# A change to a kernel

A Trainium2 kernel in Tile for eight cores. Each change is traced through the code before it is run; then its result is given, and at the end why.

## The reference

~~~python
import numpy as np
import jax
import jax.numpy as jnp
def _softmax(x, axis=-1):
    return jax.nn.softmax(x, axis=axis)
def _gelu(x):
    return jax.nn.gelu(x, approximate=True)
def _silu(x):
    return jax.nn.silu(x)
def _sigmoid(x):
    return jax.nn.sigmoid(x)
def _layernorm(x, axis=-1, eps=1e-05):
    m = jnp.mean(x, axis=axis, keepdims=True)
    v = jnp.var(x, axis=axis, keepdims=True)
    return (x - m) / jnp.sqrt(v + eps)
def _scatter_add(tgt, idx, src, axis=0):
    return tgt.at[idx].add(src)
def _segment_sum(src, seg, n):
    return jax.ops.segment_sum(src, seg, n)
kernel_name = 'mk_adaln_d1_jaxref_r4_bd6188'
def setup_float32(seed: int=0):
    np.random.seed(seed)
    _w = jnp.asarray
    def _L0_attn_setup():
        import jax, jax.numpy as jnp
        import numpy as np
        D_MODEL = 256
        N_HEADS = 16
        SEQ_LEN = 512
        BATCH = 4
        D_HEAD = D_MODEL // N_HEADS
        key = jax.random.key(0)
        ks = jax.random.split(key, 5)
        s = 1.0 / np.sqrt(D_MODEL)
        x = jax.random.normal(ks[0], (BATCH, SEQ_LEN, D_MODEL), dtype=jnp.float32)
        W_qkv = jax.random.uniform(ks[1], (3 * D_MODEL, D_MODEL), jnp.float32, -s, s)
        b_qkv = jax.random.uniform(ks[2], (3 * D_MODEL,), jnp.float32, -s, s)
        W_o = jax.random.uniform(ks[3], (D_MODEL, D_MODEL), jnp.float32, -s, s)
        b_o = jax.random.uniform(ks[4], (D_MODEL,), jnp.float32, -s, s)
        return {'x': x, 'W_qkv': W_qkv, 'b_qkv': b_qkv, 'W_o': W_o, 'b_o': b_o}
    _L0_attn_in = _L0_attn_setup()
    def _L0_ffn_setup():
        import jax, jax.numpy as jnp
        import numpy as np
        D_MODEL, D_FF, N_EXPERTS, TOP_K = (256, 512, 8, 2)
        B, S = (2, 512)
        key = jax.random.key(0)
        k1, k2, k3, k4 = jax.random.split(key, 4)
        scale = 0.02
        return {'x': jax.random.normal(k1, (B, S, D_MODEL), dtype=jnp.float32), 'gate_w': jax.random.normal(k2, (D_MODEL, N_EXPERTS), dtype=jnp.float32) * scale, 'w1': jax.random.normal(k3, (N_EXPERTS, D_MODEL, D_FF), dtype=jnp.float32) * scale, 'w2': jax.random.normal(k4, (N_EXPERTS, D_FF, D_MODEL), dtype=jnp.float32) * scale}
    _L0_ffn_in = _L0_ffn_setup()
    _L0_c = _w((lambda *s: np.random.randn(*s).astype(np.float32) * 0.05)(4, 256))
    _L0_wmod = _w((lambda *s: np.random.randn(*s).astype(np.float32) * 0.05)(256, 6 * 256) * 256 ** (-0.5))
    _d = {'L0_attn_x': _L0_attn_in['x'], 'L0_attn_W_qkv': _L0_attn_in['W_qkv'], 'L0_attn_b_qkv': _L0_attn_in['b_qkv'], 'L0_attn_W_o': _L0_attn_in['W_o'], 'L0_attn_b_o': _L0_attn_in['b_o'], 'L0_ffn_gate_w': _L0_ffn_in['gate_w'], 'L0_ffn_w1': _L0_ffn_in['w1'], 'L0_ffn_w2': _L0_ffn_in['w2'], 'L0_c': _L0_c, 'L0_wmod': _L0_wmod}
    _x0 = _d['L0_attn_x']
    _d['L0_attn_x'] = jax.random.normal(jax.random.fold_in(jax.random.key(0), 1), (4, 1024, 256), dtype=_x0.dtype)
    del _x0
    return _d
def reference_float32(L0_attn_x, L0_attn_W_qkv, L0_attn_b_qkv, L0_attn_W_o, L0_attn_b_o, L0_ffn_gate_w, L0_ffn_w1, L0_ffn_w2, L0_c, L0_wmod):
    def _L0_attn_ref(x, W_qkv, b_qkv, W_o, b_o):
        import jax, jax.numpy as jnp
        import numpy as np
        D_MODEL = 256
        N_HEADS = 16
        SEQ_LEN = 512
        BATCH = 4
        D_HEAD = D_MODEL // N_HEADS
        b, t, d = x.shape
        qkv = x @ W_qkv.T + b_qkv
        qkv = qkv.reshape(b, t, 3, N_HEADS, D_HEAD)
        Q, K, V = jnp.moveaxis(qkv, 2, 0)
        Q = Q.transpose(0, 2, 1, 3)
        K = K.transpose(0, 2, 1, 3)
        V = V.transpose(0, 2, 1, 3)
        scores = jnp.einsum('bhqd,bhkd->bhqk', Q, K) / np.sqrt(D_HEAD)
        causal = jnp.triu(jnp.full((t, t), -jnp.inf, dtype=scores.dtype), k=1)
        attn = jax.nn.softmax(scores + causal, axis=-1)
        O = jnp.einsum('bhqk,bhkd->bhqd', attn, V)
        O = O.transpose(0, 2, 1, 3).reshape(b, t, d)
        return O @ W_o.T + b_o
    def _L0_ffn_ref(x, gate_w, w1, w2):
        import jax, jax.numpy as jnp
        import numpy as np
        D_MODEL, D_FF, N_EXPERTS, TOP_K = (256, 512, 8, 2)
        B, S = (2, 512)
        router_logits = jnp.einsum('bsd,de->bse', x, gate_w)
        top_logits, top_idx = jax.lax.top_k(router_logits, TOP_K)
        top_w = jax.nn.softmax(top_logits, axis=-1)
        combine = jnp.sum(jax.nn.one_hot(top_idx, N_EXPERTS, dtype=x.dtype) * top_w[..., None], axis=-2)
        h = jax.nn.silu(jnp.einsum('bsd,edf->ebsf', x, w1))
        y = jnp.einsum('ebsf,efd->ebsd', h, w2)
        out = jnp.einsum('ebsd,bse->bsd', y, combine)
        return out
    x = L0_attn_x
    mod = (_silu(L0_c) @ L0_wmod).reshape(L0_c.shape[0], 6, 1, -1)
    sa, ca, ga, sb, cb, gb = (mod[:, 0], mod[:, 1], mod[:, 2], mod[:, 3], mod[:, 4], mod[:, 5])
    ga = (2 * (ga >= 0) - 1) * jnp.maximum(jnp.abs(ga), 0.25)
    gb = (2 * (gb >= 0) - 1) * jnp.maximum(jnp.abs(gb), 0.25)
    h = _layernorm(x, axis=-1) * (1 + ca) + sa
    x = x + ga * _L0_attn_ref(h, L0_attn_W_qkv, L0_attn_b_qkv, L0_attn_W_o, L0_attn_b_o)
    h = _layernorm(x, axis=-1) * (1 + cb) + sb
    x = x + gb * _L0_ffn_ref(h, L0_ffn_gate_w, L0_ffn_w1, L0_ffn_w2)
    return x
_drawn_inputs = setup_float32
def setup_float32(seed=0):
    import zlib
    import numpy as np
    out = dict(_drawn_inputs(seed))
    spreads = {}
    factors = {'L0_attn_W_qkv': 7.467,
     'L0_attn_b_qkv': 8.0,
     'L0_attn_W_o': 5.903,
     'L0_attn_b_o': 21.513,
     'L0_ffn_gate_w': 4.912,
     'L0_ffn_w1': 4.274,
     'L0_ffn_w2': 4.233,
     'L0_c': 3.062,
     'L0_wmod': 3.011}
    for name, (base, spread) in spreads.items():
        noise = np.random.default_rng([zlib.crc32(name.encode()), seed]).standard_normal(out[name].shape)
        drawn = base * np.exp(spread * noise) if base else spread * noise
        out[name] = jnp.asarray(drawn.astype(out[name].dtype))
    for name, factor in factors.items():
        out[name] = (out[name] * factor).astype(out[name].dtype)
    return out
def setup_inputs():
    return {k: jnp.asarray(v).astype(jnp.bfloat16) for k, v in setup_float32(0).items()}
def reference(**inputs):
    out = reference_float32(**{k: v.astype(jnp.float32) for k, v in inputs.items()})
    return jax.tree.map(lambda v: v.astype(jnp.bfloat16), out)
~~~

## The kernel

This version passes the check below.

~~~python
from contextlib import ExitStack
import ml_dtypes
import numpy as np
from concourse import bass, mybir
FP = mybir.dt.float32
BF = mybir.dt.bfloat16
HF = mybir.dt.float16
ALU = mybir.AluOpType
ACTF = mybir.ActivationFunctionType
AX = mybir.AxisListType
NEG = -1e30
ORDER = (1, 3, 2, 0)
RANKS = {}
MANUAL = set()
def input_shard_spec():
    return {
        "L0_attn_x": (("core_a", "core_b"), None, None),
        "L0_c": (("core_a", "core_b"), None),
    }
def _tables():
    bf = ml_dtypes.bfloat16
    ident = np.eye(128, dtype=np.float32)
    c = np.arange(64)
    tri = np.where(c[:, None] <= c[None, :], 0.0, NEG).astype(np.float32)
    mask = np.zeros((128, 64), np.float32)
    mask[:64] = tri
    maskq = np.zeros((128, 2, 64), np.float32)
    maskq[:64, 0] = tri.T
    maskq[64:, 1] = tri.T
    ktab = np.zeros((128, 1024), np.float32)
    qtab = np.zeros((2, 128, 512), np.float32)
    ki, kr = np.arange(1024) // 128, (np.arange(1024) % 128) // 64
    qi = np.arange(512) // 64
    for a in range(4):
        for i in range(8):
            ktab[32 * a + 17 + i] = np.where((ki == i) & (kr == 1), 1024.0, 0.0)
            for p in range(2):
                qtab[p, 32 * a + 17 + i] = np.where((i > qi) | ((i == qi) & (p == 0)), -57344.0, 0.0)
            if i:
                ktab[32 * a + 24 + i] = np.where((ki == i) & (kr == 0), 1024.0, 0.0)
                qtab[:, 32 * a + 24 + i] = np.where(i > qi, -57344.0, 0.0)
    perm = np.zeros((2, 128, 128), np.float32)
    for p in range(2):
        for n in range(128):
            perm[p, (n % 64) + 64 * (p if n < 64 else 1 - p), n] = 1.0
    ktab[0] = 1.0
    qtab[:, 0] = 1.0
    qtab[:, 1:] *= 0.25
    idq = np.zeros((128, 2, 4, 128), np.float32)
    idq[:] = ident[:, None, None, :]
    idq[0] = 0.0
    idq[0, 1, :, 16::32] = 1.0
    return [t.astype(bf) for t in (ident, mask, maskq, ktab, qtab, idq)] + [ident.astype(np.float16), perm.astype(np.float16), ident]
class Plan:
    def __init__(self, slots, ranks):
        self.tasks = []
        self.ranks = ranks
        self.names = []
        self.free = dict(slots)
    def add(self, eng, dur, fn, deps=(), prio=5.0, acq=None, rel=None, lat=0.0, kind=None, grp=None, name=None):
        self.names.append(name)
        self.tasks.append((eng, dur, fn, tuple(d for d in deps if d is not None), self.ranks.get(name, prio), acq, rel, lat, kind, grp))
        return len(self.tasks) - 1
    def run(self, emit=True):
        SEM, SWITCH = 0.15, 1.3
        n = len(self.tasks)
        free = dict(self.free)
        end = [None] * n
        engines = sorted({t[0] for t in self.tasks})
        busy = {e: 0.0 for e in engines}
        todo = {e: sorted((i for i in range(n) if self.tasks[i][0] == e), key=lambda i: (self.tasks[i][4], i)) for e in engines}
        releases = []
        order = []
        table, hold, ups, otile = "E", None, None, None
        silus, nups = {}, {}
        t = 0.0
        while any(todo.values()):
            for r in [r for r in releases if r[0] <= t + 1e-9]:
                free[r[1]] += 1
                releases.remove(r)
            moved = False
            for e in engines:
                if busy[e] > t + 1e-9:
                    continue
                for i in todo[e]:
                    _, dur, _, deps, _, acq, rel, lat, kind, grp = self.tasks[i]
                    if any(end[d] is None or end[d] + (SEM if self.tasks[d][0] != e else 0.05) > t + 1e-9 for d in deps):
                        continue
                    if acq == "o" and otile == grp:
                        acq = None
                    if acq is not None and free[acq] <= 0:
                        continue
                    if kind == "S" and hold not in (None, grp) or kind == "E" and hold is not None:
                        continue
                    if kind == "up" and ups not in (None, grp) or kind == "score" and ups is not None:
                        continue
                    if kind in ("E", "S") and table != kind:
                        dur += SWITCH
                        table = kind
                    if kind == "S":
                        silus[grp] = silus.get(grp, 0) + 1
                        hold = grp if silus[grp] < 4 else None
                    if kind == "up":
                        nups[grp] = nups.get(grp, 0) + 1
                        ups = grp if nups[grp] < 4 else None
                    if acq is not None:
                        free[acq] -= 1
                        if acq == "o":
                            otile = grp
                    busy[e] = t + dur
                    end[i] = t + dur + lat
                    if rel is not None:
                        releases.append((t + dur + SEM, rel))
                    todo[e].remove(i)
                    order.append(i)
                    moved = True
                    break
            if not moved:
                nxt = [b for b in busy.values() if b > t + 1e-9] + [r[0] for r in releases if r[0] > t + 1e-9]
                nxt += [x + d for x in end if x is not None for d in (0.05, SEM) if x + d > t + 1e-9]
                assert nxt, "plan is stuck"
                t = min(nxt)
        if emit:
            for i in order:
                self.tasks[i][2]()
        return max(end), order, end
def kernel(tc, ins, outs):
    nc = tc.nc
    out = outs[0]
    x = ins["L0_attn_x"]
    c = ins["L0_c"]
    wqkv = ins["L0_attn_W_qkv"]
    bqkv = ins["L0_attn_b_qkv"]
    wo = ins["L0_attn_W_o"]
    bo = ins["L0_attn_b_o"]
    gw = ins["L0_ffn_gate_w"]
    w1 = ins["L0_ffn_w1"]
    w2 = ins["L0_ffn_w2"]
    wmod = ins["L0_wmod"]
    names = ("tid", "tmask", "tmaskq", "tktab", "tqtab", "tidq", "tidh", "tperm", "tidf")
    t_id, t_mask, t_maskq, t_ktab, t_qtab, t_idq, t_idh, t_perm, t_idf = [nc.inline_tensor(a, name=n) for a, n in zip(_tables(), names)]
    with ExitStack() as st:
        cp = st.enter_context(tc.sbuf_pool(name="const", bufs=1))
        wk = st.enter_context(tc.sbuf_pool(name="work", bufs=4))
        ps_s = st.enter_context(tc.psum_pool(name="ps_s", bufs=2))
        ps_o = st.enter_context(tc.psum_pool(name="ps_o", bufs=1))
        ps_m = st.enter_context(tc.psum_pool(name="ps_m", bufs=2))
        ps_c = st.enter_context(tc.psum_pool(name="ps_c", bufs=1))
        def bank(name, shape=(128, 512), dt=FP):
            return ps_m.tile(list(shape), dt, name=name, tag="m")
        def chain(name, shape=(128, 512), dt=FP):
            return ps_c.tile(list(shape), dt, name=name, tag="c")
        def big(name, shape=(128, 2, 512), dt=FP):
            return ps_s.tile(list(shape), dt, name=name, tag="s")
        xn = cp.tile([128, 8, 256], BF, name="xn")
        xv = x[0].rearrange("(t p) d -> p t d", p=128)
        wmods = cp.tile([128, 2, 1536], BF, name="wmods")
        wmv = wmod.rearrange("(k p) n -> p k n", p=128)
        wqn = cp.tile([128, 6, 256], BF, name="wqn")
        crow = cp.tile([1, 256], BF, name="crow")
        identb = cp.tile([128, 128], BF, name="identb")
        idq = cp.tile([128, 2, 4, 128], BF, name="idq")
        brow = cp.tile([1, 1024], BF, name="brow")
        permh = cp.tile([128, 128], HF, name="permh")
        qtab = cp.tile([128, 512], BF, name="qtab")
        ktab = cp.tile([128, 1024], BF, name="ktab")
        maskb = cp.tile([128, 64], BF, name="maskb")
        maskq = cp.tile([128, 2, 64], BF, name="maskq")
        identh = cp.tile([128, 128], HF, name="identh")
        won = cp.tile([128, 2, 256], BF, name="won")
        identf = cp.tile([128, 128], FP, name="identf")
        gwb = cp.tile([128, 2, 8], BF, name="gwb")
        xo = cp.tile([128, 4, 256], BF, name="xo")
        zer = cp.tile([128, 512], BF, name="zer")
        ones = cp.tile([1, 128], BF, name="ones")
        neghalf = cp.tile([128, 8], FP, name="neghalf")
        wT = cp.tile([128, 2, 2, 16, 32], BF, name="wT")
        wvT = cp.tile([128, 2, 256], BF, name="wvT")
        vv = cp.tile([128, 8, 16, 17], HF, name="vv")
        QTz = cp.tile([128, 4, 4, 4, 128], HF, name="QTz")
        def manual(engines=None):
            return tc.manual_schedule() if engines is None else tc.manual_schedule(engines=engines)
        pro = ExitStack()
        pro.enter_context(manual())
        nc.sync.dma_start(out=crow[:], in_=c[:, :])
        nc.scalar.dma_start(out=xn[:, 0:4, :], in_=xv[:, 0:4, :])
        nc.scalar.dma_start(out=wqn[:], in_=wqkv.rearrange("(o p) d -> p o d", p=128))
        nc.sync.dma_start(out=identb[:], in_=t_id[:, :])
        par = nc.sync.partition_id() % 2
        nc.scalar.dma_start(out=wmods[:, :, 0:512], in_=wmv[:, :, 0:512])
        nc.scalar.dma_start(out=xn[:, 4:8, :], in_=xv[:, 4:8, :])
        nc.sync.dma_start(out=permh[:], in_=t_perm[bass.ds(par, 1), :, :].rearrange("o p c -> (o p) c"))
        nc.sync.dma_start(out=brow[:, 0:768], in_=bqkv[:].unsqueeze(0))
        nc.sync.dma_start(out=idq[:], in_=t_idq[:, :, :, :])
        nc.sync.dma_start(out=ktab[:], in_=t_ktab[:, :])
        nc.sync.dma_start(out=qtab[:], in_=t_qtab[bass.ds(par, 1), :, :].rearrange("o p c -> (o p) c"))
        nc.sync.dma_start(out=maskq[:], in_=t_maskq[:, :, :])
        nc.sync.dma_start(out=identh[:], in_=t_idh[:, :])
        nc.sync.dma_start(out=maskb[:], in_=t_mask[:, :])
        nc.sync.dma_start(out=wmods[:, :, 512:1536], in_=wmv[:, :, 512:1536])
        nc.sync.dma_start(out=won[:], in_=wo.rearrange("(o p) d -> p o d", p=128))
        nc.sync.dma_start(out=brow[:, 768:1024], in_=bo[:].unsqueeze(0))
        nc.sync.dma_start(out=identf[:], in_=t_idf[:, :])
        nc.sync.dma_start(out=gwb[:], in_=gw.rearrange("(k p) n -> p k n", p=128))
        xov = x[0].rearrange("(j s r c) d -> r s c j d", j=4, s=2, r=2, c=64)[bass.ds(par, 1)]
        for h in range(2):
            nc.sync.dma_start(out=xo[64 * h:64 * h + 64, :, :], in_=xov[:, h].rearrange("o c j d -> (o c) j d"))
        w1s = cp.tile([128, 8, 2, 512], BF, name="w1s")
        w2s = cp.tile([128, 8, 4, 256], BF, name="w2s")
        def load_experts():
            for e in range(8):
                nc.sync.dma_start(out=w1s[:, e], in_=w1[e].rearrange("(k p) n -> p k n", p=128))
                nc.sync.dma_start(out=w2s[:, e], in_=w2[e].rearrange("(k p) n -> p k n", p=128))
        nc.vector.memset(zer[:], 0.0)
        nc.vector.memset(ones[:], 1.0)
        nc.vector.memset(QTz[:, :, 0:2, :, :], 0.0)
        nc.gpsimd.memset(neghalf[:], -0.5)
        nc.gpsimd.memset(wT[:], 0.0)
        junk = chain("junk")
        def warm(n, w=512):
            for _ in range(n):
                nc.tensor.matmul(junk[:, 0:w], lhsT=zer[:, 0:128], rhs=zer[:, 0:w], start=True, stop=True, skip_group_check=True)
        warm(7)
        cc_ps = bank("cc_ps")
        for k in range(2):
            nc.tensor.matmul(cc_ps[:, k:k + 1], lhsT=crow[:, 128 * k:128 * k + 128], rhs=ones[:, 0:1], start=True, stop=True)
        cth = cp.tile([128, 2], FP, name="cth")
        ccol = cp.tile([128, 2], FP, name="ccol")
        sc = cp.tile([128, 2], BF, name="sc")
        def tanh_c():
            nc.scalar.activation(cth[:], cc_ps[:, 0:2], ACTF.Tanh, scale=0.5)
        def sc_cols():
            nc.vector.tensor_scalar_mul(ccol[:], cc_ps[:, 0:2], 0.5)
            nc.vector.scalar_tensor_tensor(sc[:], cth[:], 1.0, ccol[:], ALU.add, ALU.mult)
        mcol = cp.tile([128, 10], FP, name="mcol")
        def modcols(base, cols, alloc):
            mc_ps = alloc("mc_ps")
            for i, col in enumerate(cols):
                for m in range(2):
                    for k in range(2):
                        nc.tensor.matmul(mc_ps[:, 2 * i + m:2 * i + m + 1], lhsT=wmods[:, k, col + 128 * m:col + 128 * m + 128],
                                         rhs=sc[:, k:k + 1], start=(k == 0), stop=(k == 1))
            nc.vector.tensor_copy(mcol[:, base:base + 4], mc_ps[:, 0:4])
            nc.vector.tensor_scalar_add(mcol[:, base + 2:base + 4], mcol[:, base + 2:base + 4], 1.0)
        wps = big("wps", (128, 2, 8, 128), BF)
        def wtrans():
            for t in (2, 3, 0, 1, 4, 5):
                for k in range(2):
                    nc.tensor.transpose(wps[:, k, t, :], wqn[:, t, 128 * k:128 * k + 128], identb[:])
            nc.scalar.copy(wT[:, :, 1, :, 0:16], wps[:, :, 2:4, :].rearrange("p k t (h d) -> p k (t h) d", d=16))
            nc.scalar.activation(wT[:, :, 0, :, 0:16], wps[:, :, 0:2, :].rearrange("p k t (h d) -> p k (t h) d", d=16), ACTF.Copy, scale=0.25)
            nc.scalar.copy(wvT[:], wps[:, :, 4:6, :].rearrange("p k t c -> p k (t c)"))
        st1 = cp.tile([128, 8, 6], FP, name="st1")
        mv1 = cp.tile([128, 8, 2], FP, name="mv1")
        rs1 = cp.tile([128, 8], FP, name="rs1")
        xh = cp.tile([128, 8, 256], HF, name="xh")
        hT = cp.tile([128, 2, 1024], HF, name="hT")
        hTv = hT[:].rearrange("p k (i r c) -> p k i r c", r=2, i=8)
        KT = cp.tile([128, 4, 1024], HF, name="KT")
        def ln_stats(half):
            for t in range(4 * half, 4 * half + 4):
                nc.vector.bn_stats(st1[:, t, :], xn[:, t, :])
        def ln_rstd(half):
            ts = slice(4 * half, 4 * half + 4)
            for t in range(4 * half, 4 * half + 4):
                nc.vector.bn_aggr(mv1[:, t, :], st1[:, t, :])
            nc.vector.tensor_scalar_add(rs1[:, ts], mv1[:, ts, 1], 1e-5)
            nc.gpsimd.tensor_tensor(rs1[:, ts], rs1[:, ts], neghalf[:, 0:4], ALU.pow)
        def ln_norm(half):
            for t in range(4 * half, 4 * half + 4):
                nc.vector.tensor_scalar(xh[:, t, :], xn[:, t, :], mv1[:, t, 0:1], rs1[:, t:t + 1], ALU.subtract, ALU.mult)
        def hT_mm(half, k, tp2=None):
            tp = bank("tp", (128, 4, 128)) if half == 0 else tp2[:, k]
            for i in range(4):
                nc.tensor.matmul(tp[:, i, :], lhsT=xh[:, 4 * half + i, 128 * k:128 * k + 128], rhs=permh[:], start=True, stop=True, skip_group_check=True)
                if half == 0 and k == 0:
                    warm(1, 256)
            return tp
        def hT_evac(half, k, tp, act):
            dst = hT[:, k, 512 * half:512 * half + 512]
            src = tp.rearrange("p i c -> p (i c)")
            if act:
                nc.scalar.activation(dst, src, ACTF.Identity, scale=mcol[:, 2 + k:3 + k], bias=mcol[:, k:k + 1])
            else:
                nc.vector.tensor_scalar(dst, src, mcol[:, 2 + k:3 + k], mcol[:, k:k + 1], ALU.mult, ALU.add)
        def k_mm(n, gp):
            pp = big("pp")
            for gi in range(2):
                g = 2 * gp + gi
                for k in range(2):
                    nc.tensor.matmul(pp[:, gi, :], lhsT=wT[:, k, 1, 4 * g:4 * g + 4, :].rearrange("p a b -> p (a b)"), rhs=hT[:, k, 512 * n:512 * n + 512], start=(k == 0), stop=False)
                nc.tensor.matmul(pp[:, gi, :], lhsT=idq[:, 1, g, :], rhs=ktab[:, 512 * n:512 * n + 512], start=False, stop=True)
            return pp
        def k_evac(n, gp, pp):
            nc.scalar.copy(KT[:, 2 * gp:2 * gp + 2, 512 * n:512 * n + 512], pp[:])
        def q_mm(n, gp):
            pp = bank("ppq", (128, 2, 256))
            for gi in range(2):
                g = 2 * gp + gi
                for k in range(2):
                    nc.tensor.matmul(pp[:, gi, :], lhsT=wT[:, k, 0, 4 * g:4 * g + 4, :].rearrange("p a b -> p (a b)"), rhs=hTv[:, k, 4 * n:4 * n + 4, 0, :],
                                     start=(k == 0), stop=False, skip_group_check=True)
                nc.tensor.matmul(pp[:, gi, :], lhsT=idq[:, 0, g, :], rhs=qtab[:, 256 * n:256 * n + 256], start=False, stop=True, skip_group_check=True)
            return pp
        def q_evac(n, gp, pp, act):
            for a in range(4):
                rows = slice(32 * a, 32 * a + 32)
                dst = QTz[rows, 2 * gp:2 * gp + 2, 2 * n:2 * n + 2, a, :]
                src = pp[rows].rearrange("p g (j q) -> p g j q", j=2)
                if act:
                    nc.scalar.copy(dst, src)
                else:
                    nc.vector.tensor_copy(dst, src)
        def q_mm4(n):
            pp = big("ppq4", (128, 4, 256))
            for g in range(4):
                for k in range(2):
                    nc.tensor.matmul(pp[:, g, :], lhsT=wT[:, k, 0, 4 * g:4 * g + 4, :].rearrange("p a b -> p (a b)"), rhs=hTv[:, k, 4 * n:4 * n + 4, 0, :],
                                     start=(k == 0), stop=False, skip_group_check=True)
                nc.tensor.matmul(pp[:, g, :], lhsT=idq[:, 0, g, :], rhs=qtab[:, 256 * n:256 * n + 256], start=False, stop=True, skip_group_check=True)
            return pp
        def q_evac4(n, pp):
            for a in range(4):
                rows = slice(32 * a, 32 * a + 32)
                nc.scalar.copy(QTz[rows, :, 2 * n:2 * n + 2, a, :], pp[rows].rearrange("p g (j q) -> p g j q", j=2))
        def v_mm(n):
            pv = big("pv", (128, 4, 256))
            for i in range(4):
                kt = 4 * n + i
                for k in range(2):
                    nc.tensor.matmul(pv[:, i, :], lhsT=hT[:, k, 128 * kt:128 * kt + 128], rhs=wvT[:, k, :], start=(k == 0), stop=(k == 1), skip_group_check=True)
            return pv
        def v_evac(n, pv):
            nc.scalar.copy(vv[:, 4 * n:4 * n + 4, :, 0:16], pv[:].rearrange("p i (h d) -> p i h d", h=16))
        grow = cp.tile([128, 256], FP, name="grow")
        woTg = cp.tile([128, 2, 256], HF, name="woTg")
        xres = cp.tile([128, 4, 256], FP, name="xres")
        gw32 = cp.tile([128, 2, 8], FP, name="gw32")
        gcol = cp.tile([128, 8], FP, name="gcol")
        gsg = cp.tile([128, 4], FP, name="gsg")
        bvh = cp.tile([128, 2], HF, name="bvh")
        wong = cp.tile([128, 2, 256], HF, name="wong")
        gabo = cp.tile([128, 2], FP, name="gabo")
        gbc = cp.tile([128, 4, 128], FP, name="gbc")
        grow1 = cp.tile([128, 256], FP, name="grow1")
        w2g = cp.tile([128, 2, 4, 256], BF, name="w2g")
        L = {}
        def ls_cols():
            L["mc"] = mc = chain("mc2")
            for i, col in enumerate((768, 1024, 512, 1280)):
                for m in range(2):
                    for k in range(2):
                        nc.tensor.matmul(mc[:, 2 * i + m:2 * i + m + 1], lhsT=wmods[:, k, col + 128 * m:col + 128 * m + 128],
                                         rhs=sc[:, k:k + 1], start=(k == 0), stop=(k == 1), skip_group_check=True)
            for i in range(4):
                nc.tensor.matmul(mc[:, 8 + i:9 + i], lhsT=brow[:, 512 + 128 * i:640 + 128 * i], rhs=ones[:, 0:1], start=True, stop=True, skip_group_check=True)
        def ls_clip():
            mc = L["mc"]
            nc.vector.tensor_copy(gcol[:], mc[:, 4:12])
            nc.vector.tensor_copy(mcol[:, 4:8], mc[:, 0:4])
            nc.vector.tensor_scalar(gsg[:], gcol[:, 0:4], 0.0, 2.0, ALU.is_ge, ALU.mult)
            nc.vector.tensor_scalar_add(mcol[:, 6:8], mcol[:, 6:8], 1.0)
            nc.vector.tensor_scalar_add(gsg[:], gsg[:], -1.0)
            nc.vector.tensor_copy(bvh[:], gcol[:, 4:6])
            nc.vector.tensor_mul(gcol[:, 0:4], gcol[:, 0:4], gsg[:])
            nc.vector.scalar_tensor_tensor(gcol[:, 0:4], gcol[:, 0:4], 0.25, gsg[:], ALU.max, ALU.mult)
        def ls_wong():
            for t in range(2):
                nc.scalar.activation(wong[:, t, :], won[:, t, :], ACTF.Copy, scale=gcol[:, t:t + 1])
        def ls_wot():
            L["wo"] = chain("wo_ps", (128, 2, 2, 128), HF)
            for t in range(2):
                for k in range(2):
                    nc.tensor.transpose(L["wo"][:, k, t, :], wong[:, t, 128 * k:128 * k + 128], identh[:])
        def ls_wotg():
            nc.scalar.copy(woTg[:], L["wo"][:].rearrange("p k t c -> p k (t c)"))
        def ls_bo():
            L["bo"] = chain("bo_ps")
            for t in range(2):
                for k in range(2):
                    nc.tensor.matmul(L["bo"][:, t:t + 1], lhsT=woTg[:, k, 128 * t:128 * t + 128], rhs=bvh[:, k:k + 1], start=(k == 0), stop=(k == 1))
        def ls_gabo():
            nc.vector.tensor_mul(gabo[:], gcol[:, 6:8], gcol[:, 0:2])
            nc.vector.tensor_add(gabo[:], gabo[:], L["bo"][:, 0:2])
        def ls_gbc():
            nc.gpsimd.tensor_copy(gbc[:, 0:2, :], gabo[:].unsqueeze(2).to_broadcast([128, 2, 128]))
            nc.gpsimd.tensor_copy(gbc[:, 2:4, :], gcol[:, 2:4].unsqueeze(2).to_broadcast([128, 2, 128]))
        def ls_gr():
            L["gr"] = chain("gr_ps")
            for i in range(4):
                nc.tensor.matmul(L["gr"][:, 128 * i:128 * i + 128], lhsT=gbc[:, i, :], rhs=identf[:], start=True, stop=True, skip_group_check=True)
        def ls_grow():
            nc.scalar.copy(grow1[:], L["gr"][:, 0:256])
            nc.scalar.copy(grow[:], L["gr"][:, 256:512])
        def ls_xres():
            for j in range(4):
                nc.gpsimd.tensor_add(xres[:, j, :], xo[:, j, :], grow1[:])
            nc.gpsimd.tensor_copy(gw32[:], gwb[:])
        outb = [cp.tile([128, 256], BF, name=f"outb{j}") for j in range(4)]
        every = [cp.tile([128, 8, 256], BF, name=f"every{j}") for j in range(4)]
        h2T = cp.tile([128, 2, 512], HF, name="h2T")
        x2s = cp.tile([128, 4, 256], FP, name="x2s")
        cws = cp.tile([128, 4, 8], FP, name="cws")
        accs = cp.tile([128, 4, 256], FP, name="accs")
        nc.scalar.activation(cth[:], zer[:, 0:2], ACTF.Tanh)
        ln_stats(0)
        ln_rstd(0)
        tanh_c()
        sc_cols()
        wtrans()
        modcols(0, (0, 256), bank)
        warm(2, 256)
        ln_norm(0)
        tps = [hT_mm(0, k) for k in range(2)]
        for k in range(2):
            hT_evac(0, k, tps[k][:], k == 0)
        warm(3, 256)
        b16 = idq[0:1].rearrange("o t g (a e) -> o t (g a) e", e=32)
        nc.vector.tensor_scalar_mul(b16[:, 0, :, 0:16], brow[:, 0:256].rearrange("o (h d) -> o h d", d=16), 0.25)
        nc.vector.tensor_copy(b16[:, 1, :, 0:16], brow[:, 256:512].rearrange("o (h d) -> o h d", d=16))
        ln_stats(1)
        ln_rstd(1)
        pp = k_mm(0, 0)
        k_evac(0, 0, pp)
        pp = q_mm(0, 0)
        q_evac(0, 0, pp, False)
        ln_norm(1)
        nc.gpsimd.memset(vv[:, :, :, 16:17], 1.0)
        nc.gpsimd.memset(QTz[:, :, 2:4, :, :], 0.0)
        plan = Plan({"s": 2, "m": 2, "c": 1, "o": 1, "P": 4, "PD": 3, "gg": 4}, RANKS)
        add = plan.add
        B = {}
        ready = {"K0": None, "K1": None}
        def put(key, f):
            def g():
                B[key] = f()
            return g
        add("DVE", 4.5, lambda: None, prio=-10.0)
        c1 = add("CLK", 4.3, lambda: None)
        c2 = add("CLK", 1.0, lambda: None, [c1])
        k0 = add("PE", 1.6, put(("k0",), lambda: k_mm(0, 1)), prio=0.8, acq="s", name="k0p")
        k0 = add("ACT", 0.91, lambda: k_evac(0, 1, B["k0",]), [k0], prio=0.8, rel="s", name="k0e")
        q0 = add("PE", 0.8, put(("q0",), lambda: q_mm(0, 1)), prio=0.8, acq="m", name="q0p")
        q0 = add("ACT", 1.92, lambda: q_evac(0, 1, B["q0",], True), [q0], prio=0.8, rel="m", name="q0e")
        def hT_both():
            tp = big("tp2h", (128, 2, 4, 128))
            for k in range(2):
                hT_mm(1, k, tp)
            return tp
        hm = add("PE", 1.0, put(("hT",), hT_both), [c2], prio=1.0, acq="s", name="hp")
        he = add("ACT", 1.35, lambda: [hT_evac(1, k, B["hT",][:, k], True) for k in range(2)], [hm], prio=1.0, rel="s", name="he")
        def vtask(n, deps, prio):
            m = add("PE", 1.1, put(("v", n), lambda: v_mm(n)), deps, prio=prio, acq="s", name=f"vp{n}")
            return add("ACT", 0.91, lambda: v_evac(n, B["v", n]), [m], prio=prio, rel="s", name=f"ve{n}")
        v0 = vtask(0, [], 1.05)
        kdone = []
        for gp in range(2):
            m = add("PE", 1.6, put(("k", gp), lambda gp=gp: k_mm(1, gp)), [he], prio=1.1, acq="s", name=f"kp{gp}")
            kdone.append(add("ACT", 0.91, lambda gp=gp: k_evac(1, gp, B["k", gp]), [m], prio=1.1, rel="s", name=f"ke{gp}"))
        m = add("PE", 1.6, put(("q",), lambda: q_mm4(1)), [he], prio=1.2, acq="s", name="qp")
        q1 = add("ACT", 3.62, lambda: q_evac4(1, B["q",]), [m], prio=1.2, rel="s", name="qe")
        v1 = vtask(1, [he], 1.3)
        add("SP", 0.5, load_experts, prio=9.0)
        l1 = add("PE", 0.6, ls_cols, prio=1.5, acq="c", name="late")
        l2 = add("DVE", 1.0, ls_clip, [l1], prio=1.5, rel="c", name="late")
        l3 = add("ACT", 0.8, ls_wong, [l2], prio=1.5, name="late")
        l4 = add("PE", 0.4, ls_wot, [l3], prio=1.5, acq="c", name="late")
        l5 = add("ACT", 0.48, ls_wotg, [l4], prio=1.5, rel="c", name="late")
        l6 = add("PE", 0.2, ls_bo, [l5], prio=1.5, acq="c", name="late")
        l7 = add("DVE", 0.3, ls_gabo, [l6], prio=1.5, rel="c", name="late")
        l8 = add("POOL", 0.7, ls_gbc, [l7])
        l9 = add("PE", 1.0, ls_gr, [l8], prio=1.5, acq="c", name="late")
        l10 = add("ACT", 0.6, ls_grow, [l9], prio=1.5, rel="c", name="late")
        lx = add("POOL", 2.7, ls_xres, [l10])
        c3 = add("CLK", 18.0, lambda: None, [c2])
        lw = [add("POOL", 2.4, lambda e=e: nc.gpsimd.tensor_mul(w2g[:, e], w2s[:, 6 + e], grow[:].unsqueeze(1).to_broadcast([128, 4, 256])), [l10, c3], prio=8.0) for e in range(2)]
        def plan_max(j, gp, base):
            nk = 256 * (j + 1)
            cmx = cp.tile([128, 2, 8], FP, name=f"cmx{j}{gp}")
            def mm(key, k0, w, hs):
                M = B[key] = bank("M")
                for i, hl in enumerate(hs):
                    g, a = 2 * gp + hl // 4, hl % 4
                    nc.tensor.matmul(M[:, w * i:w * i + w], lhsT=QTz[:, g, j, a, :], rhs=KT[:, g, k0:k0 + w], start=(i == 0), stop=True, skip_group_check=True)
                if k0 + w == nk:
                    nh = len(hs)
                    d = M[:, 512 - 256 * nh:512].rearrange("p (h t r c) -> p h t r c", h=nh, t=2, r=2)
                    for i in range(nh):
                        nc.tensor.matmul(d[:, i, :, 0, :], lhsT=identb[:], rhs=maskq[:], start=False, stop=True, skip_group_check=True)
            def red(key, k0, hs):
                nc.vector.reduce_max(cmx[:, k0 // 512, hs[0]:hs[0] + len(hs)], B[key][:].rearrange("p (h c) -> p h c", h=len(hs)), axis=AX.X)
            rs = []
            for c0 in range(0, nk, 512):
                w = min(512, nk - c0)
                for hs in ([[h] for h in range(8)] if w == 512 else [[h, h + 1] for h in range(0, 8, 2)]):
                    key = ("M", j, gp, c0, hs[0])
                    deps = [kdone[gp]] if c0 >= 512 else [k0] if gp else []
                    deps.append(q1 if j >= 2 else q0 if gp else c1)
                    m = add("PE", 0.27 + 0.07 * len(hs) * (c0 + w == nk), lambda key=key, c0=c0, w=w, hs=hs: mm(key, c0, w, hs), deps, prio=base, acq="m", name=f"M{j}{gp}")
                    rs.append(add("DVE", 0.6, lambda key=key, c0=c0, hs=hs: red(key, c0, hs), [m], prio=base, rel="m", name=f"R{j}{gp}"))
            def f_c16():
                cm = cmx[:, 0, :]
                if nk > 512:
                    cm2 = wk.tile([128, 8], FP, name="cm2")
                    nc.vector.tensor_max(cm2[:], cmx[:, 0, :], cmx[:, 1, :])
                    cm = cm2[:]
                c16 = B["c16", j, gp] = wk.tile([128, 8], HF, name="c16")
                nc.vector.tensor_scalar_mul(c16[:], cm, -1.0)
            def f_ct():
                ct = B["ct", j, gp] = chain("ct", (4, 2, 128), HF)
                for gi in range(2):
                    nc.tensor.transpose(ct[:, gi, :], B["c16", j, gp][:, 4 * gi:4 * gi + 4], identh[:])
            def f_nm():
                nm = B["nm", j, gp] = wk.tile([4, 2, 128], HF, name="nm")
                nc.vector.tensor_copy(nm[:], B["ct", j, gp][:])
            def f_row(a, eng):
                eng.dma_start(out=QTz[32 * a + 16:32 * a + 17, 2 * gp:2 * gp + 2, j, a, :], in_=B["nm", j, gp][a:a + 1, :, :])
            t1 = add("DVE", 0.35, f_c16, rs, prio=0.3, name=f"fin{j}{gp}")
            t2 = add("PE", 0.25, f_ct, [t1], prio=0.3, acq="c", name=f"fin{j}{gp}")
            t3 = add("DVE", 0.2, f_nm, [t2], prio=0.3, rel="c", name=f"fin{j}{gp}")
            return [add("SP" if a % 2 == 0 else "POOL", 0.55, lambda a=a: f_row(a, nc.sync if a % 2 == 0 else nc.gpsimd), [t3], prio=0.0, lat=2.2) for a in range(4)]
        Os = {}
        PD = [cp.tile([128, 4, 256], HF, name=f"PD{i}") for i in range(3)]
        for t in PD:
            nc.gpsimd.memset(t[:, :, 0:64], 0.0)
        pdn = [0]
        def plan_exp(j, gp, rows, base):
            pvs = []
            for g in (2 * gp, 2 * gp + 1):
                for u in range(j + 1):
                    kts = (2 * j + 1, 2 * j) if u == 0 else (2 * u - 2, 2 * u - 1)
                    key = (j, g, u)
                    def score(key=key, g=g, u=u, kts=kts):
                        S = B["S", key] = big("S")
                        if u == 0:
                            A = S[:, 0, :].rearrange("p (b a c) -> p b a c", b=2, a=4)
                            nc.tensor.matmul(A[:, 0], lhsT=KT[:, g, 128 * kts[0]:128 * kts[0] + 128], rhs=QTz[:, g, j, :, 64:128], start=True, stop=True, skip_group_check=True)
                            for half in range(2):
                                o = A[:, 1] if half == 0 else S[:, 1, 0:256].rearrange("p (a c) -> p a c", a=4)
                                nc.tensor.matmul(o, lhsT=KT[:, g, 128 * kts[1]:128 * kts[1] + 128], rhs=QTz[:, g, j, :, 64 * half:64 * half + 64],
                                                 start=(half == 1), stop=True, skip_group_check=True)
                            nc.tensor.matmul(S[:, 0, :].rearrange("p (b c) -> p b c", c=64), lhsT=identb[:], rhs=maskb[:].unsqueeze(1).to_broadcast([128, 8, 64]),
                                             start=False, stop=True, skip_group_check=True)
                        else:
                            for i, kt in enumerate(kts):
                                nc.tensor.matmul(S[:, i, :], lhsT=KT[:, g, 128 * kt:128 * kt + 128], rhs=QTz[:, g, j, :, :].rearrange("p a q -> p (a q)"),
                                                 start=True, stop=True, skip_group_check=True)
                    def expo(key=key, u=u):
                        S = B["S", key]
                        if u == 0:
                            P = B["P", key] = PD[pdn[0] % 3]
                            pdn[0] += 1
                            nc.scalar.activation(P[:].rearrange("p a (b c) -> p b a c", c=64)[:, 1:4], S[:].rearrange("p i (b a c) -> p (i b) a c", b=2, a=4)[:, 0:3], ACTF.Exp)
                        else:
                            P = B["P", key] = wk.tile([128, 2, 4, 128], HF, name="P")
                            nc.scalar.activation(P[:].rearrange("p i a q -> p i (a q)"), S[:], ACTF.Exp)
                    def pv(key=key, g=g, u=u, kts=kts):
                        first = j not in Os
                        if first:
                            Os[j] = ps_o.tile([128, 16, 17], FP, name="O")
                        P = B["P", key]
                        for i, kt in enumerate(kts):
                            for a in range(4):
                                nc.tensor.matmul(Os[j][:, 4 * g + a, :], lhsT=P[:, a, 128 * i:128 * i + 128] if u == 0 else P[:, i, a, :], rhs=vv[:, kt, 4 * g + a, :],
                                                 start=first, stop=True, skip_group_check=True)
                                first = False
                    t1 = add("PE", 0.53 + 0.13 * (u == 0), score, rows, prio=base + 0.02 * u, acq="s", kind="score", name=f"S{j}{g}")
                    t2 = add("ACT", 0.91 - 0.21 * (u == 0), expo, [t1], prio=base, rel="s", acq="PD" if u == 0 else "P", kind="E", name=f"X{j}{g}")
                    pvs.append(add("PE", 0.21, pv, [t2, v1 if kts[0] >= 4 else v0], prio=base - 0.05, acq="o", rel="PD" if u == 0 else "P", grp=j, name=f"V{j}{g}"))
            return pvs
        def plan_post(j, pvs):
            x2 = x2s[:, j, :]
            cw = cws[:, j, :]
            V = {}
            def w(name, shape, dt=FP):
                V[name] = wk.tile(shape, dt, name=name)
                return V[name]
            def a1():
                nc.vector.reciprocal(w("rl", [128, 16])[:], Os[j][:, :, 16])
                nc.vector.tensor_mul(w("On", [128, 16, 16], HF)[:], Os[j][:, :, 0:16], V["rl"][:].unsqueeze(2).to_broadcast([128, 16, 16]))
            def a2():
                V["ot"] = chain("ot", (128, 2, 128), HF)
                for k in range(2):
                    nc.tensor.transpose(V["ot"][:, k, :], V["On"][:, 8 * k:8 * k + 8, :].rearrange("p h d -> p (h d)"), identh[:])
            def a3():
                nc.vector.tensor_copy(w("oT", [128, 2, 128], HF)[:], V["ot"][:])
            def a4():
                V["ap"] = chain("ap_")
                for k in range(2):
                    nc.tensor.matmul(V["ap"][:, 0:256], lhsT=V["oT"][:, k, :], rhs=woTg[:, k, :], start=(k == 0), stop=(k == 1))
            def a5():
                nc.vector.tensor_add(x2, V["ap"][:, 0:256], xres[:, j, :])
                nc.vector.bn_stats(w("st2", [128, 6])[:], x2)
                nc.vector.bn_aggr(w("mv2", [128, 2])[:], V["st2"][:])
                nc.vector.tensor_scalar_add(w("rs2", [128, 1])[:], V["mv2"][:, 1:2], 1e-5)
            def a6():
                nc.gpsimd.tensor_tensor(V["rs2"][:], V["rs2"][:], neghalf[:, 0:1], ALU.pow)
            def a7():
                nc.vector.tensor_scalar(w("xh2", [128, 256])[:], x2, V["mv2"][:, 0:1], V["rs2"][:], ALU.subtract, ALU.mult)
            def a8():
                V["tp2"] = chain("tp2", (128, 2, 128))
                for k in range(2):
                    nc.tensor.transpose(V["tp2"][:, k, :], V["xh2"][:, 128 * k:128 * k + 128], identf[:])
            def a9():
                w("h2f", [128, 2, 128])
                for k in range(2):
                    nc.vector.tensor_scalar(V["h2f"][:, k, :], V["tp2"][:, k, :], mcol[:, 6 + k:7 + k], mcol[:, 4 + k:5 + k], ALU.mult, ALU.add)
            def b1():
                nc.gpsimd.tensor_copy(h2T[:, :, 128 * j:128 * j + 128], V["h2f"][:])
            def b2():
                V["lg"] = chain("lg")
                for k in range(2):
                    nc.tensor.matmul(V["lg"][:, 0:8], lhsT=V["h2f"][:, k, :], rhs=gw32[:, k, :], start=(k == 0), stop=(k == 1))
            def b3():
                nc.vector.tensor_copy(w("lgs", [128, 8])[:], V["lg"][:, 0:8])
                nc.vector.max(w("m8", [128, 8])[:], V["lgs"][:])
                nc.vector.tensor_scalar_mul(w("nm1", [128, 1])[:], V["m8"][:, 0:1], -1.0)
            def b4():
                nc.scalar.activation(w("ee", [128, 8])[:], V["lgs"][:], ACTF.Exp, bias=V["nm1"][:])
            def b5():
                nc.vector.scalar_tensor_tensor(cw, V["lgs"][:], V["m8"][:, 1:2], V["ee"][:], ALU.is_ge, ALU.mult, accum_out=w("csum", [128, 1])[:])
                nc.vector.reciprocal(V["csum"][:], V["csum"][:])
                nc.vector.tensor_scalar_mul(cw, cw, V["csum"][:])
            t = add("DVE", 0.55, a1, pvs, prio=0.1, rel="o", name=f"post{j}")
            t = add("PE", 0.15, a2, [t], prio=0.1, acq="c", name=f"post{j}")
            t = add("DVE", 0.2, a3, [t], prio=0.1, rel="c", name=f"post{j}")
            t = add("PE", 0.28, a4, [t, l5], prio=0.1, acq="c", name=f"post{j}")
            t = add("DVE", 1.2, a5, [t, lx], prio=0.1, rel="c", name=f"post{j}")
            t = add("POOL", 0.98, a6, [t], prio=-1.0)
            t = add("DVE", 0.28, a7, [t], prio=0.1, name=f"post{j}")
            t = add("PE", 0.55, a8, [t], prio=0.1, acq="c", name=f"post{j}")
            t = add("DVE", 0.66, a9, [t, l2], prio=0.1, rel="c", name=f"post{j}")
            th = add("POOL", 0.34, b1, [t], prio=-1.0)
            t = add("PE", 0.15, b2, [t, lx], prio=0.1, acq="c", name=f"post{j}")
            t = add("DVE", 0.5, b3, [t], prio=0.1, rel="c", name=f"post{j}")
            t = add("ACT", 0.2, b4, [t], prio=0.1, kind="E", name=f"post{j}")
            t = add("DVE", 0.6, b5, [t], prio=0.1, name=f"post{j}")
            return th, t
        def plan_moe(j, th, tc_, base):
            ts = slice(128 * j, 128 * j + 128)
            acc = accs[:, j, :]
            def up(e0):
                hp = B["hp", j, e0] = big("hp", (128, 2, 4, 128))
                for i in range(2):
                    for ft in range(4):
                        for k in range(2):
                            nc.tensor.matmul(hp[:, i, ft, :], lhsT=w1s[:, e0 + i, k, 128 * ft:128 * ft + 128], rhs=h2T[:, k, ts], start=(k == 0), stop=(k == 1))
            def silu(e0):
                gg = B["gg", j, e0] = wk.tile([128, 2, 4, 128], BF, name="gg")
                nc.scalar.activation(gg[:], B["hp", j, e0][:], ACTF.Silu)
            def down(e0, es):
                yp = B["yp", j, e0, es[0]] = bank("yp", (128, 2, 256))
                for i in es:
                    w = w2g[:, i] if e0 == 6 else w2s[:, e0 + i]
                    for ft in range(4):
                        nc.tensor.matmul(yp[:, i, :], lhsT=B["gg", j, e0][:, i, ft, :], rhs=w[:, ft, :], start=(ft == 0), stop=(ft == 3))
            def comb(e0, es):
                for i in es:
                    yp = B["yp", j, e0, es[0]]
                    c1 = cws[:, j, e0 + i:e0 + i + 1]
                    if e0 + i == 0:
                        nc.vector.tensor_scalar_mul(acc, yp[:, i, :], c1)
                    else:
                        nc.vector.scalar_tensor_tensor(outb[j][:] if e0 + i == 7 else acc, yp[:, i, :], c1, acc, ALU.mult, ALU.add)
            last = j == order[-1]
            def fin():
                nc.vector.tensor_mul(acc, acc, grow[:])
                nc.vector.tensor_add(acc, acc, x2s[:, j, :])
            def send():
                B["n", j] = cl.remote_dma_broadcast_einops(every[j][:], outb[j][:], remote_sem=cl.sems[j], repeat="R p f -> S p R f")
            def recv():
                cl.wait_inc(cl.sems[j], B["n", j], acquire=[every[j][:]])
            def store(h, p, eng):
                ov = out.rearrange("b (j s r c) d -> r s j c b d", j=4, s=2, r=2, c=64)
                eng.dma_start(out=ov[p, h, j], in_=every[j][64 * h:64 * h + 64].rearrange("q (b p) d -> q p b d", p=2)[:, p])
            prev = tc_
            for e0 in range(0, 8, 2):
                t = add("PE", 1.06, lambda e0=e0: up(e0), [th], prio=base, acq="s", kind="up", grp=j, name=f"U{j}")
                t = add("ACT", 0.91, lambda e0=e0: silu(e0), [t], prio=base, rel="s", acq="gg", kind="S", grp=j, name=f"G{j}")
                if e0 == 6:
                    prev = add("DVE", 0.8, fin, [prev, l10], prio=0.9, name=f"F{j}")
                for es in ([0], [1]) if last and e0 == 6 else ([0, 1],):
                    n = len(es)
                    d = add("PE", 0.53 * n, lambda e0=e0, es=es: down(e0, es), [t, tc_] + lw * (e0 == 6), prio=1.7, acq="m", rel="gg" if es[-1] else None, name=f"D{j}")
                    prev = add("DVE", 0.4 * n, lambda e0=e0, es=es: comb(e0, es), [d, prev], prio=1.0, rel="m", name=f"C{j}")
            t = add("POOL", 0.1, send, [prev], prio=0.0, lat=9.0)
            t = add("POOL", 0.1, recv, [t], prio=9.0)
            for i in range(4):
                on_pool = last and i >= 2
                eng = nc.gpsimd if on_pool else nc.scalar if last and i == 1 else nc.sync
                add("POOL" if on_pool else "SP", 0.55, lambda i=i, eng=eng: store(i // 2, i % 2, eng), [t], prio=9.5 if on_pool else 5.0)
        order = ORDER
        G = [(j, gp) for j in order for gp in range(2)]
        rows = [plan_max(j, gp, 0.9 if i == 0 else 2.0 + 0.1 * i) for i, (j, gp) in enumerate(G)]
        for n, j in enumerate(order):
            pvs = [p for gp in range(2) for p in plan_exp(j, gp, rows[2 * n + gp], 3.0 + 0.1 * (2 * n + gp))]
            th, tw = plan_post(j, pvs)
            plan_moe(j, th, tw, 4.0 + 0.1 * n)
        with tc.collective(replica_groups=[list(range(8))], shared_outs=[e[:] for e in every], sems=4) as cl:
            span, _, _ = plan.run()
        pro.close()
~~~

## The check

Each version is built for the chip and then run in the instruction-level simulator with its race detector on. The run must end, and the outputs must be finite and agree with the reference within bounds. A version can fail by a data race, a semaphore race, a deadlock, NaN or inf, wrong values, a read of memory that it has not written, or a refusal by the build. The simulator fills memory that was never written with NaN and refuses most reads of bytes that still belong to an earlier tile. Tile gives a tile its slot at its first write; tiles of one tag take their slots in the order in which the code first writes them, while other ready work may be reordered; a deadlock over slots is found when the kernel is built. The race detector takes semaphore waits and drains, with what follows from them, as order. Queue order serves between TensorE's matmuls and transposes, except in the row-tile case below; on another engine it does not order a compute instruction's write after an earlier compute instruction's read, whatever the distance. It also counts as data races, when nothing orders them, two engines on one PSUM bank and 32-partition quadrant, reads included; two matmuls from different row tiles of one tiling mode into one bank and quadrant; and two Pool instructions in which different Q7 cores both read or both write the same 16 partitions, the cores being counted from each operand's start partition. A wait on an engine's compute instruction covers its earlier compute instructions. Most reads of SBUF or PSUM bytes last written under another tensor's name are refused, padding included.

## Change 1, to the kernel above

~~~diff
--- before.py
+++ after.py
@@ -9,8 +9,17 @@
 ACTF = mybir.ActivationFunctionType
 AX = mybir.AxisListType
 NEG = -1e30
-ORDER = (1, 3, 2, 0)
-RANKS = {}
+ORDER = (0, 3, 2, 1)
+RANKS = {"C0": 2.62, "C1": 3.57, "C3": 5.67, "D0": 6.83, "D2": 5.20, "D3": 2.88, "F1": 0.29, "F2": 5.60, "F3": 6.34, "G0": 2.69, "G1": 3.86, "G2": 4.56, "G3":
+         3.00, "M00": -0.03, "M10": 3.35, "M11": 2.60, "M20": 1.62, "M21": 0.28, "M30": -2.24, "M31": -0.91, "R00": 5.64, "R01": 0.42, "R10": 4.25,
+         "R11": 0.85, "R20": 1.48, "R21": 2.91, "R31": 1.53, "S00": 5.30, "S01": 6.93, "S02": 2.97, "S03": 2.46, "S10": 1.80, "S11": 2.74, "S12":
+         1.87, "S13": 0.44, "S20": 3.52, "S21": 0.61, "S22": 0.76, "S23": 6.81, "S30": 3.10, "S31": 4.95, "S32": 5.97, "S33": 5.79, "U0": 3.12, "U1":
+         5.39, "U2": 1.98, "U3": 6.00, "V00": 2.86, "V01": 2.71, "V02": 1.72, "V03": 4.15, "V10": 3.24, "V11": 2.23, "V12": 3.63, "V13": 1.61, "V20":
+         2.65, "V21": 3.37, "V22": 3.73, "V23": 3.85, "V30": 5.92, "V32": 2.79, "V33": 7.79, "X02": 2.42, "X03": 3.59, "X10": 4.99, "X11": 3.46,
+         "X13": 2.33, "X20": 3.56, "X21": 4.47, "X22": 5.87, "X23": 0.64, "X30": 5.31, "X31": 3.71, "X32": 2.91, "X33": 1.34, "fin01": 7.55, "fin10":
+         3.13, "fin11": 4.57, "fin20": 4.02, "fin21": 1.38, "fin30": 0.25, "fin31": 3.27, "he": 2.31, "hp": 1.18, "k0e": 2.77, "k0p": 2.00, "ke0":
+         1.23, "ke1": 0.57, "kp0": 2.74, "kp1": 2.84, "late": 1.94, "post0": 0.11, "post1": 3.39, "post2": 1.70, "post3": 3.55, "q0p": 0.15, "qe":
+         3.72, "qp": 1.77, "ve0": 0.28, "vp0": 4.70, "vp1": 2.75}
 MANUAL = set()
 def input_shard_spec():
     return {
~~~

### Trace

1. The diff has two hunks.
 - `ORDER` goes from `(1, 3, 2, 0)` to `(0, 3, 2, 1)`. This feeds `G`, the `rows` list, the `base` priorities, and `last = j == order[-1]`, which is now j=1.
 - `RANKS` goes from `{}` to a table. `self.ranks.get(name, prio)` takes a task's priority from it by name.
 - No tile, shape, tag, semaphore or instruction is added. Only emission order and the block treated as last change. The tags concerned are s (2), m (2), c (1), o (1), P and gg (4 each in `wk`), the untracked `wk` tags, and the three `PD` tiles.

2. Does j=0 going first read anything not yet made? For (0,0), `nk` is 256, w=256, and the heads go in pairs (0,1), (2,3), (4,5), (6,7).
 - The reads are `KT[:, 0:2, 0:256]` from `k_evac(0, 0, pp)` and `QTz` j=0 from `q_evac(0, 0, pp, False)`. Both are emitted before the plan.
 - For gp=1 the deps are `[k0] if gp` and `q0`.
 - j≥2 waits on `q1`, and its c0=512 part on `kdone[gp]`.
 - Scores wait on `rows`, whose chain holds all those reductions. `pv` waits on v1 where `kts[0] >= 4`, otherwise v0.
 - No dependency is keyed to position in `order`, so this closes at `deps.append(q1 if j >= 2 else q0 if gp else c1)`.

3. Do the mask columns of j=0 stay inside the bank?
 - nh=2 gives `M[:, 512 - 512:512]` as h2 t2 r2 c64, which is 512 columns.
 - The head with i=0 has start=True. By the Trainium skill's PSUM page this clears the bank's bits, so the second head overwrites its clear columns, and the mask matmul then adds.
 - For j=1, nh=1 gives columns 256 to 511.
 - Both are in range.

4. Can a rank put a consumer before its producer? `run` takes a task only when `end[d]` is set for every dep and past its time, so the consumer is appended to `order` later. Emission is therefore topological for any ranks. Lambdas find their `B[...]` entries, and `V[...]` fills along one chain. `Os[j]` gets start=True on whichever pv of j is emitted first, and `first` is evaluated at emission, so the clearing matmul is always first.

5. Can the ranks reorder accumulation in `acc`?
 - The combs are chained through `prev`.
 - `fin` sits before e0=6 in the same chain.
 - The comb with `e0 + i == 0` comes first by that chain.
 - For j=1 as last, es=[0] and [1] share rank D1, and ties go by index. `rel="gg"` is on [1], which follows [0] on PE.
 - This closes.

6. Slots for the tracked tags: a task with `acq` starts only with `free[acq] > 0`, except a `pv` of the j that already holds o, and a release is credited after the releasing task has been emitted. The emission list is thus itself a serial execution that respects the counts. Tile takes slots from a free pool, so out-of-order release within a tag (R00 at 5.64 against R01 at 0.42, for example) does not by itself close a cycle.

7. Untracked tags in `wk`, bufs=4.
 - `cm2` is written for j=2 and 3 by two gp, four tiles.
 - Every `plan_post` tag has one tile per j, four in all.
 - `c16` and `nm` have eight each.
 - A cycle on `c16` needs four `f_c16` emitted with their `f_ct` pending. fin01 at 7.55 and fin11 at 4.57 rank late on both DVE and PE. A masked M costs 0.34 and the slot turnaround 0.15+0.34+0.15=0.64, above R's 0.6, so DVE gets gaps, and PE has gaps while both m slots are full. One or two pending are expected, not four.
 - `nm` is read by row DMAs at priority 0.0, first on SP and POOL.
 - The printed lines leave this unlikely rather than excluded.

8. Can the planner stick at `assert nxt, "plan is stuck"`?
 - o is held by one j until its `a1`. If another j filled P (4) and then both s tiles, the holder's remaining scores could not start.
 - S01 at 6.93 is below S30 at 3.10. However, S01 needs only rows(0,0), whose M and R begin near 4.5, while M30 needs `q1`. That follows hp after c2 (5.3), he (1.35), qp (1.6) and qe (3.62), so about 14. Sixteen reductions at 0.6 then put rows(3,0) past 23.
 - j=0 therefore has room to finish.
 - j=1 is subtler. M11 (2.60) and M10 (3.35) are ready before `q1`, and M30 at -2.24 overtakes them afterwards. If only one half of j=1 finished early, V12 could hold o for long. The full event list cannot be walked by hand here, so the point is possible, not shown.

9. Can ups and silus lock? `ups` bars scores until the four ups of a group are emitted. One S tile may wait under `hold` while the other s slot circulates hp to silu. All four gg are enough for one group, then `hold` clears and b4 (kind E) may run, so the downs of that group get `tc_`. The next group waits for gg. No lock is found.

10. `PD[pdn[0] % 3]` rotates, while the count "PD" is only a number. Could an expo take a PD tile whose pv is not yet emitted?
 - That needs the pv of rotation n pending while n+1 or n+2 has been released and n+3 starts.
 - Within one j the rotations are four, and V33 at 7.79 delays only itself. Later j's pvs cannot release while o is held, so at most the fourth rotation of the same j is exposed, about ten microseconds of exponentials later. A 0.21 pv fits a PE gap before that.
 - Across j it can happen with an exponential of the next j between two u=0 ones of the current j, its pv barred by o. Sequence X00, X01, X30, X02, X03, X31 would overwrite X30's tile and give wrong values without any race.
 - By step 8's times X02 comes well before X30. Interleaving with j=1 (S13 at 0.44, S10 at 1.80) remains the open route.
 - No sequence is established that reaches it.

11. Cross-core order: the program is the same on every core, and `sems[j]` is one per j. `send` precedes `recv` through its dep. If j=1 is not the last to finish, its store on `nc.scalar` and those on `nc.gpsimd` only stall those queues until data that was sent earlier arrives. Peers' sends do not depend on later work here, so there is no cycle. Stores for j=1 write `ov[p, h, j]`, disjoint from the other j.

12. Data races: PSUM tiles are distinct banks, and Tile generates the semaphores from accesses in emission order. A permutation of tasks therefore brings new waits with it. `QTz` row DMAs precede scores by `rows`, and the M matmuls of that (j, gp) precede the DMA through the reductions. Other (j, gp) touch other columns.

13. Weighing: correctness rests on the planner's deps and counts, which hold for any ranks. The riskiest spot is the `PD` rotation (wrong values), then a stuck plan or `c16` slots (deadlock). Neither is certain, and estimated times keep j=0 ahead of j=3. For the main reads the line that closes is the `end[d] is None` test in `run`. A pass is the likelier forecast, with real residue on step 10.

Verdict before the run: it passes the check (chance of passing: 64 in 100).

### Result

The version produced NaN or inf.

~~~text
concourse.bass_interp.WorkerFailure: Worker process crashed during simulation: 1 (exit code 1), 2 (exit code 1), 3 (exit code 1), 4 (exit code 1), 5 (exit code 1), 6 (exit code 1), 7 (exit code 1), 8 (exit code 1)
Worker 1 raised bass_rust.NonfiniteError: rl_1703 has 800 nonfinite elements, 2.44140625%
(The other workers' errors are in this exception's `raised`, and on stderr.)
~~~

## Trying a fix

Step 10: the new `RANKS` likely let `PD[pdn[0] % 3]` overwrite an unread tile while the count "PD" still had room. Foreign diagonal weights can be all zero, giving the reciprocal in rl_1703 its 800 nonfinite elements. A repair must hand out only tiles whose `pv` is emitted.

~~~diff
--- before.py
+++ after.py
@@ -533,5 +533,5 @@
         for t in PD:
             nc.gpsimd.memset(t[:, :, 0:64], 0.0)
-        pdn = [0]
+        pdfree = list(PD)
         def plan_exp(j, gp, rows, base):
             pvs = []
@@ -558,6 +558,5 @@
                         S = B["S", key]
                         if u == 0:
-                            P = B["P", key] = PD[pdn[0] % 3]
-                            pdn[0] += 1
+                            P = B["P", key] = pdfree.pop(0)
                             nc.scalar.activation(P[:].rearrange("p a (b c) -> p b a c", c=64)[:, 1:4], S[:].rearrange("p i (b a c) -> p (i b) a c", b=2, a=4)[:, 0:3], ACTF.Exp)
                         else:
@@ -574,4 +573,6 @@
                                                  start=first, stop=True, skip_group_check=True)
                                 first = False
+                        if u == 0:
+                            pdfree.append(P)
                     t1 = add("PE", 0.53 + 0.13 * (u == 0), score, rows, prio=base + 0.02 * u, acq="s", kind="score", name=f"S{j}{g}")
                     t2 = add("ACT", 0.91 - 0.21 * (u == 0), expo, [t1], prio=base, rel="s", acq="PD" if u == 0 else "P", kind="E", name=f"X{j}{g}")
~~~

The planner credits "PD" only after the releasing `pv` has been emitted, so `pdfree` holds a tile whenever an `expo` runs, and no unread tile can be chosen. Task order, ranks, tile count and space stay the same, and the build has already accepted that order. What remains is a second fault hidden behind the first, in the later MoE or send part, or another source of the zero sums. Chance of passing: 86 in 100.

The patched version passed the check.

The pass confirms that handing out tiles by release removes the nonfinite values. It does not show which block lost its tile, or that its row sums underflowed; the patched version was not run on a chip. The patch cures the fault and keeps `ORDER` and every rank. Only the choice of tile and the waits that follow from it can differ. The printed `P` and `gg` tiles come from a pool, so no second counter needs mending.

## Why change 1 failed

The rule comes from the code: "PD" is a number, and any u = 0 `pv` may return a unit, while the counter names a tile by age. With `RANKS` empty, V priorities rose with gp and place in `ORDER`, ties going by index, so the oldest tile tended to be freed first. Now V30 has 5.92 while V31 keeps 3.0 + 0.2 - 0.05 = 3.15.

On a chip the same instruction stream would read the overwritten tile, so harm would follow too (not run).

The trace in hindsight. Step 10 found the place, stated the condition correctly and even wrote a fatal sequence, then let it go. It said V33 "delays only itself" and that a `pv` fits a PE gap. It did not compare V30 with the unlisted V31, which lets a younger tile be released first. Its "at most the fourth rotation of the same j is exposed" is false too: an exponential does not need "o", so a diagonal exponential of the next j can take the tile of a pending `pv` of the current j once a younger one has been released. It also took from step 8 that "j=0 therefore has room to finish"; of j = 0, step 8 timed only S01, which needs gp = 0. S02 and S03 wait for `fin01` at 7.55, a rank quoted in step 7 and not carried over; step 13's "estimated times keep j=0 ahead of j=3" rests on the same gap.

Step 13's first sentence is false: counts hold for any ranks, but a count does not say which tile is free. Step 10 also overlooked that a foreign tile may leave a zero row sum, which the reciprocal turns into inf. Step 7's 0.34 for a masked M holds for one head; with pairs it is 0.27 + 0.14 = 0.41. Step 7 also calls the row DMAs at priority 0.0 first on POOL, but `a6` and `b1` have -1.0 there and go before them. Step 1 counts two hunks, but the diff has one hunk with two changes; step 5 speaks of a rank D1, which the table does not list, so those tasks share the default 1.7. None of the slips in steps 1, 5 and 7 bears on the failure. The stuck plan and `c16` worries were not reported; the patched version leaves those lines unchanged and passed.

To carry over. When a change reorders tasks by priority, check every hand-rotated buffer whose index advances by a counter while its permission is only a count: the tile handed out must be one whose last reader has already been emitted.
